# A change to a kernel

A Trainium2 kernel in raw Bass. Each change is traced through the code before it is run; then its result is given, and at the end why.

## The inputs

The reference program's inputs, by name, type and shape:

~~~text
x: float32 [6250, 64]
src: int32 [206250]
dst: int32 [206250]
edge_attr_16: float32 [206250, 16]
edge_attr_32: float32 [206250, 32]
L0_gnn_W1: float32 [80, 64]
L0_gnn_b1: float32 [64]
L0_gnn_Wres: float32 [64, 64]
L0_gnn_bres: float32 [64]
L1_gnn_Wq0: float32 [64, 64]
L1_gnn_bq0: float32 [64]
L1_gnn_Wk0: float32 [64, 64]
L1_gnn_bk0: float32 [64]
L1_gnn_Wv0: float32 [64, 64]
L1_gnn_bv0: float32 [64]
L1_gnn_We0: float32 [32, 64]
L1_gnn_Ws0: float32 [64, 64]
L1_gnn_bs0: float32 [64]
L1_gnn_Wq1: float32 [64, 64]
L1_gnn_bq1: float32 [64]
L1_gnn_Wk1: float32 [64, 64]
L1_gnn_bk1: float32 [64]
L1_gnn_Wv1: float32 [64, 64]
L1_gnn_bv1: float32 [64]
L1_gnn_We1: float32 [32, 64]
L1_gnn_Ws1: float32 [64, 64]
L1_gnn_bs1: float32 [64]
L1_gnn_Wq2: float32 [64, 64]
L1_gnn_bq2: float32 [64]
L1_gnn_Wk2: float32 [64, 64]
L1_gnn_bk2: float32 [64]
L1_gnn_Wv2: float32 [64, 64]
L1_gnn_bv2: float32 [64]
L1_gnn_We2: float32 [32, 64]
L1_gnn_Ws2: float32 [64, 64]
L1_gnn_bs2: float32 [64]
L1_gnn_prelu_a: float32 []
~~~

## The kernel

This version passes the check below. Parts that the changes do not touch are left out, as marked.

~~~python
import numpy as np
from contextlib import ExitStack
import concourse.bass as bass
# ... lines 4 to 9 stand in the diff
BIG = 1.0e30
EPS = 1e-5
T = 8
BE = 128 * T
W = 64
class Sizes:
    def __init__(self, n, e):
        self.n = n
        self.e = e
        self.blocks = -(-e // BE)
        self.blocks += self.blocks % 2
        self.tiles = -(-(n + 1 + W) // 128)
        self.nc = self.tiles * 128
        self.idle = n + 1
        self.smax = W + self.blocks + -(-(n + 1) // W) + 3
        assert self.idle + W <= self.nc and self.smax <= 512
class At:
    def __init__(self, i, c):
        self.i, self.c = i, c
    def __add__(self, d):
        return At(self.i, self.c + d)
    def __sub__(self, d):
        return At(self.i, self.c - d)
    @property
    def slot(self):
        return self.c % 3
    def times(self, k, add):
        return self.i * k + (self.c // 3 * k + add)
    def value(self):
        return self.i * 3 + self.c
def gnn_program(nc, z, a):
    ctx = ExitStack()
    with ctx:
        build(nc, z, a, ctx)
def build(nc, z, a, ctx):
    B, NCOL, NT, SM = z.blocks, z.nc, z.tiles, z.smax
    N = z.n
    def sb(name, shape, dt=F32):
        return ctx.enter_context(nc.sbuf_tensor(name, shape, dt))
    def pb(name, shape, dt=F32):
        return ctx.enter_context(nc.psum_tensor(name, shape, dt))
    def sem(name):
        return ctx.enter_context(nc.semaphore(name))
# ... lines 53 to 59 stand in the diff
    bd16 = sb("bd16", [128, T * 64])
    wkvq = sb("wkvq", [65, 3, 192])
    bd32 = sb("bd32", [128, 3, 256])
    wskip = sb("wskip", [65, 3, 64])
# ... lines 64 to 69 stand in the diff
    bf = sb("bf", [128, SM])
    tbl = sb("tbl", [128, 2, SM], I32)
    ntr = sb("ntr", [128, 1], I32)
    fl = sb("fl", [1, 2, B], I32)
    flf = sb("flf", [1, 2, B])
    wi = sb("wi", [1, 2, B], I32)
    pe_ = sb("pe_", [1, 4, B + 1])
    pcol = sb("pcol", [128, 2, 2])
    cmp_ = sb("cmp_", [128, 2, SM])
    dlh = sb("dlh", [128, 2, 128])
    ones = sb("ones", [128, 128])
# ... lines 81 to 125 stand in the diff
    def op(k, f, *waits):
        count[k] += 1
        def run(e):
            for s, v in waits:
                e.wait_ge(s, v)
            f(e).then_inc(done[k], 1)
        queue[k].append(run)
        return done[k], count[k]
    def dma(k, s, n, f, *waits):
        def run(e):
            for q, v in waits:
                e.wait_ge(q, v)
            f(e).then_inc(s, 16)
        queue[k].append(run)
        return s, n
    def last(k):
        return done[k], count[k]
    s_w = sem("s_w")
    nw = [0]
    def load(out, src, k="S"):
        nw[0] += 16
        dma(k, s_w, nw[0], lambda e, out=out, src=src: e.dma_start(out, src))
# ... lines 148 to 151 left out
    x_t = dma("S", s_x, 16, lambda e: e.dma_start(XR[:, :, :], a["x"].rearrange("(t p) c -> p t c", p=128)))
    dma("A", s_fl, 16, lambda e: e.dma_start(fl[:, 0, :], a["dst_first"]))
    fl_t = dma("A", s_fl, 32, lambda e: e.dma_start(fl[:, 1, :], a["dst_last"]))
    zb = op("V", lambda e: e.memset(bd16[:, :], 0.0))
    zb2 = op("V", lambda e: e.memset(bd32[:, :, :], 0.0))
    queue["S"].append(lambda e: e.wait_ge(*zb2))
    load(w1[0:64, :], a["W1"][0:64, :])
    load(w1[64:65, :], row(a["b1"], 1))
# ... lines 160 to 163 left out
    for l in range(3):
        for m, c in enumerate("kvq"):
            load(wkvq[0:64, l, 64 * m:64 * m + 64], a[f"W{c}{l}"])
            load(wkvq[64:65, l, 64 * m:64 * m + 64], row(a[f"b{c}{l}"], 1))
# ... lines 168 to 170 left out
        load(wskip[64:65, l, :], row(a[f"bs{l}"], 1))
    load(pra[:, :], a["prelu"].rearrange("(a m) -> a m", a=1).to_broadcast([64, 1]))
    w_t = (s_w, nw[0])
    op("G", lambda e: e.memset(ident[:, :], 0.0))
    op("G", lambda e: e.memset(cmat[:, :], 0.0))
    op("G", lambda e: e.memset(e0[:, :], 0.0))
    g0 = op("G", lambda e: e.memset(ones[:, :], 1.0))
    op("G", lambda e: e.affine_select(out=ident[:, :], in_=ident[:, :], compare_op=ALU.not_equal, fill=1.0,
                                      base=0, pattern=[[-1, 128]], channel_multiplier=1), g0)
    op("G", lambda e: e.affine_select(out=cmat[:, :], in_=cmat[:, :], compare_op=ALU.not_equal, fill=1.0,
                                      base=-127, pattern=[[128, W]], channel_multiplier=1))
# ... lines 182 to 188 stand in the diff
    v = op("V", lambda e: e.tensor_scalar(wi[:, 1, :], wi[:, 0, :], 6, None, ALU.arith_shift_right), v)
    v = op("V", lambda e: e.memset(pe_[:, :, :], 0.0), v)
    v = op("V", lambda e: e.memset(pe_[:, 3, :], 1.0), v)
    v = op("V", lambda e: e.tensor_copy(pe_[:, 0, 0:B], wi[:, 1, :]), v)
    v = op("V", lambda e: e.tensor_scalar(pe_[:, 0, 0:B], pe_[:, 0, 0:B], 1.0, None, ALU.add), v)
    v = op("V", lambda e: e.tensor_tensor_scan(pe_[:, 1, 1:B + 1], pe_[:, 3, 0:B], pe_[:, 0, 0:B], 0.0,
                                               ALU.mult, ALU.add), v)
    v = op("V", lambda e: e.scalar_tensor_tensor(pe_[:, 2, 0:B], pe_[:, 1, 0:B], -float(W), flf[:, 0, :],
                                                 ALU.mult, ALU.add), v)
    v = op("V", lambda e: e.tensor_tensor(pe_[:, 0, 0:B - 1], pe_[:, 2, 1:B], pe_[:, 2, 0:B - 1], ALU.subtract), v)
    v = op("V", lambda e: e.memset(pe_[:, 0, B - 1:B], 0.0), v)
    HB = B // 2
    for k in range(2):
        op("P", lambda e, k=k: e.matmul(pQ[0:HB, k:k + 1], pe_[:, 1, 1 + k:B + 1:2], ones[0:1, 0:1],
                                        start=True, stop=True), v, g_t)
        op("P", lambda e, k=k: e.matmul(pQ[0:HB, 2 + k:3 + k], pe_[:, 0, k:B:2], ones[0:1, 0:1],
                                        start=True, stop=True))
    p = op("P", lambda e: e.matmul(pQ[:, 4:5], ones[0:1, :], flf[:, 0, 0:1], start=True, stop=True))
    v = op("V", lambda e: e.tensor_copy(pcol[0:HB, :, :], pQ[0:HB, 0:4].rearrange("p (a b) -> p a b", a=2)), p)
    f0 = sb("f0", [128, 1])
    op("V", lambda e: e.tensor_copy(f0[:, :], pQ[:, 4:5]))
    for k in range(2):
        op("V", lambda e, k=k: e.tensor_scalar(cmp_[0:HB, k, :], iof[0:HB, :], pcol[0:HB, 0, k:k + 1], None,
                                               ALU.is_ge), v)
        v2 = op("V", lambda e, k=k: e.tensor_scalar(dlh[0:HB, k, :], ones[0:HB, :], pcol[0:HB, 1, k:k + 1], None,
                                                    ALU.mult))
    for k in range(2):
        op("P", lambda e, k=k: e.matmul(pS[:, 0:SM], ones[0:HB, :], cmp_[0:HB, k, :],
                                        start=k == 0, stop=k == 1), v2)
    for k in range(2):
        p = op("P", lambda e, k=k: e.matmul(pG[:, 0:SM], dlh[0:HB, k, :], cmp_[0:HB, k, :],
                                            start=k == 0, stop=k == 1))
    idle = float(z.idle)
    v = op("V", lambda e: e.scalar_tensor_tensor(bf[:, :], iof[:, :], float(W), pG[:, 0:SM], ALU.mult, ALU.add), p)
    v = op("V", lambda e: e.tensor_scalar(bf[:, :], bf[:, :], f0[:, 0:1], idle, ALU.add, ALU.min), v)
    v3 = op("V", lambda e: e.tensor_scalar(cmp_[:, 0, :], pS[:, 0:SM], float(B), idle, ALU.is_ge, ALU.mult), v)
# ... lines 225 to 247 stand in the diff
        s = op("A", lambda e: e.activation(st[:, 2, :], st[:, 1, :], ACT.Sqrt), v)
# ... lines 249 to 255 stand in the diff
            for j in range(m):
                w = [v, g_t] if c < 2 else [evs[c - 2]]
                pt = op("P", lambda e, c=c, j=j: e.transpose(bank[c % 2][0:64, 128 * j:128 * j + 128],
                                                             WK[:, 4 * c + j, :], ident[:, :]), *w)
            evs.append(op("A", lambda e, c=c, m=m: e.activation(
                hT[0:64, 512 * c:512 * c + 128 * m], bank[c % 2][0:64, 0:128 * m], ACT.Relu), pt))
# ... lines 262 to 270 stand in the diff
            for j in range(m):
                w = [evs[c // 2]] + ([free[c - 2]] if c >= 2 else [w_t])
                pt = op("P", lambda e, c=c, j=j: e.matmul(
# ... lines 274 to 293 stand in the diff
            n = min(512, NCOL - 512 * c)
            sl = slice(512 * c, 512 * c + n)
            wc = slice(0, n)
            buf = fbuf[:, 0, 0:n]
            buf2 = fbuf[:, 1, 0:n]
# ... lines 299 to 309 stand in the diff
            if kind == "mean":
                v = op("V", lambda e, buf=buf, sl=sl: e.tensor_scalar(hT[0:64, sl], buf, 0.0, None, ALU.max), v)
            elif kind == "mid":
                v = op("V", lambda e, buf=buf, buf2=buf2: e.tensor_scalar(buf2, buf, 0.0, pra[:, 0:1], ALU.min,
                                                                         ALU.mult), v)
                v = op("V", lambda e, buf=buf, buf2=buf2, sl=sl: e.scalar_tensor_tensor(
                    hT[0:64, sl], buf, 0.0, buf2, ALU.max, ALU.add), v)
            else:
                v = op("V", lambda e, buf=buf, sl=sl: e.tensor_copy(hT[0:64, sl], buf), v)
            op("V", lambda e, sl=sl: e.memset(acc[:, sl], 0.0))
            evs.append(v)
        return evs
    def add_rows(evs):
        bank = [pE[0], pE[1]]
        out = []
        for c in range(-(-NT // 8)):
            m = min(8, NT - 8 * c)
            for j in range(m):
                t = 8 * c + j
                w = [evs[t // 4]] + ([out[c - 2]] if c >= 2 else [])
                pt = op("P", lambda e, c=c, j=j, t=t: e.transpose(bank[c % 2][:, 64 * j:64 * j + 64],
                                                                  hT[0:64, 128 * t:128 * t + 128],
                                                                  ident[0:64, 0:64]), *w)
            out.append(op("V", lambda e, c=c, m=m: e.tensor_tensor(
                XR[:, 8 * c:8 * c + m, :], XR[:, 8 * c:8 * c + m, :],
                bank[c % 2][:, 0:64 * m].rearrange("p (t c) -> p t c", t=m), ALU.add), pt))
        return out
    spare = sem("spare")
    def edge_pass(name, kind, l, heads, start, qtab, kvtab, eat, ready):
# ... lines 339 to 360 stand in the diff
        s_g = [sem(f"{name}_g{u}") for u in range(3)]
        stage = {k: {o[2:]: o[0] for o in order[k]} for k in order}
        pos = {k: {o[2:]: n for n, o in enumerate(order[k])} for k in order}
# ... lines 364 to 371 stand in the diff
            e.sem_inc(spare, 1)
        def ge16(e, sems, per, s):
            e.wait_ge(sems[s.slot], s.times(16 * per, 16 * per))
        def v_O(e, s):
            u = s.slot
            ge16(e, s_i, 1, s)
            after(e, "P", "agg7", s - 3)
            return e.scalar_tensor_tensor(
                O[u][:, :, :], sdn[u][:, T:2 * T].unsqueeze(2).to_broadcast([128, T, W]),
                bf[:, bass.ds(s.value(), 1)],
                iof[:, 0:W].unsqueeze(1).to_broadcast([128, T, W]), ALU.subtract, ALU.is_equal)
# ... lines 383 to 389 stand in the diff
            if isinstance(s.i, int) and s.i == 0 and s.c == 0:
                return e.memset(cont[u][:, :], 0.0)
            return e.tensor_scalar(cont[u][:, :], sdn[before][:, 2 * T - 1:2 * T],
                                   bf[:, bass.ds(s.value(), 1)], None, ALU.is_equal)
        def v_kj(e, s):
            u = s.slot
            ge16(e, s_g, T, s)
            after(e, "P", "e1", s)
            after(e, "V", "alpha", s - 1)
            return e.tensor_tensor(kj[:, :, :], G[u][:, :, 0:64],
                                   pE[u][:, :].rearrange("p (j c) -> p j c", c=64), ALU.add)
        def v_vj(e, s):
            u = s.slot
            return e.tensor_tensor(vj[u][:, :, :], G[u][:, :, 64:128],
# ... lines 404 to 410 stand in the diff
            after(e, "V", "prod", s)
            return e.tensor_reduce(al[u][:, 0:H * T].rearrange("p (h j) -> p j h", h=H),
                                   kj[:, :, :].rearrange("p j (h c) -> p j h c", h=H), AX.X, ALU.add)
# ... lines 414 to 469 stand in the diff
            else:
# ... lines 471 to 478 stand in the diff
            if att:
                after(e, "V", "vj", s - 3)
                return e.matmul(pE[u][:, 0:256], ea[u][:, 0:128], bd32[:, l, :], start=True, stop=True)
            after(e, "A", "relu", s - 3)
            return e.matmul(pE[u][:, :], ea[u][:, 0:128], bd16[:, :], start=True, stop=False)
        def p_e1(e, s):
            u = s.slot
            return e.matmul(pE[u][:, 256:512], ea[u][:, 128:256], bd32[:, l, :], start=True, stop=True)
# ... lines 487 to 505 stand in the diff
            hold(e)
            return e.transpose(pAT[0:H * T, :], al[u][:, 0:H * T], ident[:, :])
        def p_Fb(e, s):
            after(e, "V", "scan", s)
            hold(e)
            return e.transpose(pFb[:, 0:H * T], Fs[0:H * T, :], ident[0:H * T, 0:H * T])
        def p_Mn(e, s, j):
# ... lines 513 to 526 stand in the diff
            if j == 0:
                if att:
                    after(e, "V", "vals", s)
                else:
# ... lines 531 to 581 stand in the diff
                    table[k][part](e, s, int(o[2 + len(part):])).then_inc(prog[k], 1)
# ... lines 583 to 589 stand in the diff
                    e.wait_ge(*w)
# ... lines 591 to 612 stand in the diff
                after(e, "A", "tb", s - 3)
                for h in range(2):
                    e.dma_start(dr[u][T * h:T * h + T, :],
                                a["dr"][bass.ds(b, 1)].rearrange("a p c -> (a p) c")).then_inc(s_l[u], 16)
        def sync(e):
            for w in ready:
# ... lines 619 to 626 stand in the diff
            ge16(e, s_i, 1, s)
            hold(e)
            after(e, "V", "vj", s - 3)
            hold(e)
            for j in range(T):
                e.indirect_dma_start(G[u][:, j, :], None, kvtab,
                                     bass.IndirectOffsetOnAxis(ap=sdn[u][:, j:j + 1], axis=0)).then_inc(s_g[u], 16)
        def pool(e):
            for w in ready:
# ... lines 636 to 643 stand in the diff
        queue["S"].append(sync)
# ... lines 645 to 662 stand in the diff
    o1 = dma("S", s_o, 16, lambda e: e.dma_start(
        a["out"][0:128 * full, :].rearrange("(t p) c -> p t c", p=128), XR[:, 0:full, :]), out[-1])
    if N % 128:
        o1 = dma("S", s_o, 32, lambda e: e.dma_start(a["out"][128 * full:N, :], XR[0:N % 128, full, :]))
    queue["S"].append(lambda e: e.wait_ge(*o1))
    block = ctx.enter_context(nc.Block())
    @block.sync
    def _(e):
        for f in queue["S"]:
            f(e)
    @block.gpsimd
    def _(e):
        for f in queue["G"]:
            f(e)
    @block.scalar
    def _(e):
        for f in queue["A"]:
# ... lines 680 to 685 left out
    def _(e):
        for f in queue["P"]:
            f(e)
def layout(x, src, dst, edge_attr_16, edge_attr_32, z):
# ... lines 690 to 695 left out
    s[:z.e] = src
# ... lines 697 to 702 left out
    out["sdn"] = np.ascontiguousarray(np.concatenate([s3, d3, nx], axis=1).transpose(0, 2, 1))
# ... lines 704 to 716 left out
def arrays_of(inputs, z):
    out = layout(*(np.asarray(inputs[k]) for k in ("x", "src", "dst", "edge_attr_16", "edge_attr_32")), z)
# ... lines 719 to 725 left out
def kernel(**inputs):
    import concourse.bacc as bacc
    from concourse.bass_utils import run_bass_kernel_spmd
    z = Sizes(inputs["x"].shape[0], inputs["src"].shape[0])
    arrays = arrays_of(inputs, z)
    nc = bacc.Bacc("TRN2", target_bir_lowering=False, num_devices=1)
    a = {k: nc.dram_tensor(f"in_{k}", v.shape, mybir.dt.from_np(v.dtype), kind="ExternalInput").ap()
         for k, v in arrays.items()}
    a["out"] = nc.dram_tensor("out_0", (z.n, 64), F32, kind="ExternalOutput").ap()
# ... lines 735 to 737 left out
~~~

## The check

Each version is built for the chip and then run in the instruction-level simulator with its race detector on. The run must end, and the outputs must be finite and agree with the reference within bounds. A version can fail by a data race, a semaphore race, a deadlock, NaN or inf, wrong values, a read of memory that it has not written, or a refusal by the build. The simulator fills memory that was never written with NaN and refuses most reads of bytes that still belong to an earlier tile.

## Change 1, to the kernel above

~~~diff
--- before.py
+++ after.py
@@ -4,6 +4,7 @@
 from concourse import mybir
 F32 = mybir.dt.float32
 I32 = mybir.dt.int32
+BF16 = mybir.dt.bfloat16
 ALU = mybir.AluOpType
 ACT = mybir.ActivationFunctionType
 AX = mybir.AxisListType
@@ -53,7 +54,8 @@
     XR = sb("XR", [128, NT, 64])
     WK = sb("WK", [128, NT, 64])
     hT = sb("hT", [65, NCOL])
-    acc = sb("acc", [128, NCOL])
+    acc = sb("acc", [66, NCOL])
+    SQ = sb("SQ", [128, NT, 64])
     st = sb("st", [128, 4, NT])
     w1 = sb("w1", [65, 64])
     wr = sb("wr", [65, 64])
@@ -64,6 +66,9 @@
     pra = sb("pra", [64, 1])
     ident = sb("ident", [128, 128])
     cmat = sb("cmat", [128, W])
+    cmb = sb("cmb", [128, W], BF16)
+    idb = sb("idb", [128, 128], BF16)
+    sel = sb("sel", [66, 2, 64])
     e0 = sb("e0", [64, 1])
     ioi = sb("ioi", [128, SM], I32)
     iof = sb("iof", [128, SM])
@@ -81,45 +86,52 @@
     n3 = sb("n3", [1, 2, SM])
     fbuf = sb("fbuf", [64, 2, 512])
     stg = sb("stg", [128, 2, 4, 192])
+    stq = sb("stq", [128, 2, 4, 192], BF16)
+    rq = sb("rq", [128, 4, 64])
     G = [sb(f"G{u}", [128, T, 128]) for u in range(3)]
     sdn = [sb(f"sdn{u}", [128, 3 * T], I32) for u in range(3)]
     ea = [sb(f"ea{u}", [128, 256]) for u in range(3)]
     dr = [sb(f"dr{u}", [16, 128], I32) for u in range(3)]
-    qw = [sb(f"qw{u}", [W, 64]) for u in range(3)]
+    qw = [sb(f"qw{u}", [W, 192], BF16) for u in range(3)]
     O = [sb(f"O{u}", [128, T, W]) for u in range(3)]
-    OTs = [sb(f"OTs{u}", [W, T, 128]) for u in range(3)]
+    Ob = [sb(f"Ob{u}", [128, T, W], BF16) for u in range(3)]
+    OTs = [sb(f"OTs{u}", [W, T, 128], BF16) for u in range(3)]
     kj = sb("kj", [128, T, 64])
     vj = [sb(f"vj{u}", [128, T, 64]) for u in range(3)]
-    vals = [sb(f"vals{u}", [128, T, 128]) for u in range(3)]
+    vals = [sb(f"vals{u}", [128, T, 66]) for u in range(3)]
     al = [sb(f"al{u}", [128, 2 * T]) for u in range(3)]
     tb = [sb(f"tb{u}", [16, 128]) for u in range(3)]
-    flg = sb("flg", [16, 128])
+    flg = [sb(f"flg{u}", [16, 128]) for u in range(3)]
     Fs = sb("Fs", [16, 128])
-    fw = [sb(f"fw{u}", [128, T, 4]) for u in range(3)]
+    fw = [sb(f"fw{u}", [128, T, 8], BF16) for u in range(3)]
     cont = [sb(f"cont{u}", [128, 1]) for u in range(3)]
-    cr = sb("cr", [128, 4])
+    cr = sb("cr", [128, 8], BF16)
+    fm = sb("fm", [128, T, 2])
     pbm = sb("pbm", [W, T + 1])
     X = sb("X", [W, 2, T + 1])
-    Mm = sb("Mm", [W, 4])
+    Mm = sb("Mm", [W, 2])
+    Mb = sb("Mb", [W, 8], BF16)
+    X1 = sb("X1", [W, 2, T + 1])
+    d1 = sb("d1", [128, T, 2])
     df = sb("df", [W, 2])
-    fb = sb("fb", [W, 128])
+    fb = sb("fb", [W, 66])
     dd = sb("dd", [128, T, 2])
     pE = [pb(f"pE{u}", [128, T * 64]) for u in range(3)]
-    pOT = pb("pOT", [W, T * 128])
+    pOT = pb("pOT", [W, T * 128], BF16)
+    pY = pb("pY", [128, 512])
     pQ = pb("pQ", [128, 512])
-    pY = pOT[:, 0:512]
     pS = pb("pS", [128, 512])
     pG = pb("pG", [128, 512])
     pAT = pS[0:16, 0:128]
     pFb = pS[:, 128:144]
-    pMn = pS[0:W, 160:160 + 4 * (T + 1)]
-    pMe = pS[:, 200:200 + 4 * T]
-    pFac = pG[:, 64:65]
-    def dram(name, shape):
-        return nc.dram_tensor(name, shape, F32, kind="Internal").ap()
-    PT = dram("PT", [NCOL, 64])
+    pMn = pS[0:W, 160:160 + 5 * (T + 1)]
+    pMe = pS[:, 256:256 + 5 * T]
+    pFac = pG[0:66, 64:65]
+    def dram(name, shape, dt=F32):
+        return nc.dram_tensor(name, shape, dt, kind="Internal").ap()
+    PT = dram("PT", [NCOL, 192], BF16)
     KV = [dram(f"KV{l}", [NCOL, 128]) for l in range(3)]
-    QT = [dram(f"QT{l}", [NCOL, 64]) for l in range(3)]
+    QT = [dram(f"QT{l}", [NCOL, 192], BF16) for l in range(3)]
     queue = {k: [] for k in "VAPGS"}
     done = {k: sem(f"done_{k}") for k in "VAPG"}
     count = dict.fromkeys("VAPG", 0)
@@ -182,7 +194,17 @@
     op("G", lambda e: e.affine_select(out=e0[:, :], in_=e0[:, :], compare_op=ALU.not_equal, fill=1.0,
                                       base=0, pattern=[[1, 1]], channel_multiplier=1))
     op("G", lambda e: e.iota(ioi[:, :], pattern=[[1, SM]], base=0, channel_multiplier=0))
+    op("G", lambda e: e.memset(sel[:, :, :], 1.0))
+    gs = last("G")
+    op("G", lambda e: e.affine_select(out=sel[:, 0, :], in_=sel[:, 0, :], compare_op=ALU.is_equal, fill=0.0,
+                                      base=-64, pattern=[[0, 64]], channel_multiplier=1), gs)
+    op("G", lambda e: e.affine_select(out=sel[:, 1, :].rearrange("p (a b) -> p a b", a=2),
+                                      in_=sel[:, 1, :].rearrange("p (a b) -> p a b", a=2),
+                                      compare_op=ALU.is_equal, fill=0.0,
+                                      base=-64, pattern=[[-1, 2], [0, 32]], channel_multiplier=1), gs)
     g_t = last("G")
+    op("V", lambda e: e.tensor_copy(cmb[:, :], cmat[:, :]), g_t)
+    op("V", lambda e: e.tensor_copy(idb[:, :], ident[:, :]), g_t)
     io_t = op("V", lambda e: e.tensor_copy(iof[:, :], ioi[:, :]), g_t)
     op("V", lambda e: e.tensor_copy(flf[:, :, :], fl[:, :, :]), fl_t)
     v = op("V", lambda e: e.tensor_tensor(wi[:, 0, :], fl[:, 1, :], fl[:, 0, :], ALU.subtract))
@@ -225,23 +247,23 @@
     v = op("V", lambda e: e.tensor_tensor(bf[:, :], bf[:, :], cmp_[:, 0, :], ALU.max), v3)
     op("V", lambda e: e.tensor_copy(tbl[:, 1, :], bf[:, :]), v)
     op("V", lambda e: e.tensor_scalar(tbl[:, 0, :], pS[:, 0:SM], float(B - 1), None, ALU.min))
-    v = op("V", lambda e: e.tensor_scalar(n3[:, 0, :], iof[0:1, :], 3.0, 2.0, ALU.mult, ALU.add))
+    v = op("V", lambda e: e.tensor_scalar(n3[:, 0, :], iof[0:1, :], 3.0, 3.0, ALU.mult, ALU.add))
     v = op("V", lambda e: e.tensor_scalar(n3[:, 0, :], n3[:, 0, :], pe_[:, 1, B:B + 1], None, ALU.is_le), v)
     v = op("V", lambda e: e.tensor_reduce(n3[:, 1, 0:1], n3[:, 0, :], AX.X, ALU.add), v)
     t_t = op("V", lambda e: e.tensor_copy(ntr[0:1, :], n3[:, 1, 0:1]), v)
     op("V", lambda e: e.memset(hT[64:65, :], 1.0))
     op("V", lambda e: e.memset(pMe, 0.0))
-    op("V", lambda e: e.memset(flg[:, :], 0.0))
     op("V", lambda e: e.memset(acc[:, :], 0.0))
     for u in range(3):
-        op("V", lambda e, u=u: e.memset(vals[u][:, :, 64:128], 1.0))
+        op("V", lambda e, u=u: e.memset(flg[u][:, :], 0.0))
+        op("V", lambda e, u=u: e.memset(vals[u][:, :, 64:66], 1.0))
     def norm_rows(xt):
         bank = [pQ, pY]
         v = op("V", lambda e: e.tensor_reduce(st[:, 0, :], XR[:, :, :], AX.X, ALU.add), xt)
         v = op("V", lambda e: e.tensor_scalar(st[:, 0, :], st[:, 0, :], 1.0 / 64, None, ALU.mult), v)
         v = op("V", lambda e: e.tensor_tensor(WK[:, :, :], XR[:, :, :], st[:, 0, :].unsqueeze(2).to_broadcast(
             [128, NT, 64]), ALU.subtract), v)
-        sq = acc[:, 0:NT * 64].rearrange("p (t c) -> p t c", c=64)
+        sq = SQ[:, :, :]
         v = op("V", lambda e: e.tensor_tensor(sq, WK[:, :, :], WK[:, :, :], ALU.mult), v)
         v = op("V", lambda e: e.tensor_reduce(st[:, 1, :], sq, AX.X, ALU.add), v)
         v = op("V", lambda e: e.tensor_scalar(st[:, 1, :], st[:, 1, :], 1.0 / 64, EPS, ALU.mult, ALU.add), v)
@@ -249,7 +271,6 @@
         v = op("V", lambda e: e.reciprocal(st[:, 3, :], st[:, 2, :]), s)
         v = op("V", lambda e: e.tensor_tensor(WK[:, :, :], WK[:, :, :], st[:, 3, :].unsqueeze(2).to_broadcast(
             [128, NT, 64]), ALU.mult), v)
-        op("V", lambda e: e.memset(acc[:, 0:NT * 64], 0.0))
         evs = []
         for c in range(-(-NT // 4)):
             m = min(4, NT - 4 * c)
@@ -262,9 +283,10 @@
         return evs
     s_t = [sem(f"s_t{l}") for l in range(2)]
     nt = [0, 0]
-    def tables(evs, lhs_n, weights, outs):
+    def tables(evs, lhs_n, weights, kv, qt):
         bank = [pE[0], pE[1]]
-        free = []
+        free, qs = [], []
+        nt0 = nt[0]
         for c in range(-(-NT // 2)):
             m = min(2, NT - 2 * c)
             g = (c // 2) % 2
@@ -274,20 +296,37 @@
                     bank[c % 2][:, lhs_n * j:lhs_n * j + lhs_n], hT[:, 256 * c + 128 * j:256 * c + 128 * j + 128],
                     weights, start=True, stop=True), *w)
             w = [pt] + ([(s_t[g], nt[g])] if c % 2 == 0 and nt[g] else [])
+            if c % 2 == 0 and len(qs) > 1:
+                w.append(qs[-2])
             ev = op("A", lambda e, c=c, m=m, g=g: e.activation(
                 stg[:, g, 2 * (c % 2):2 * (c % 2) + m, 0:lhs_n],
                 bank[c % 2][:, 0:lhs_n * m].rearrange("p (t c) -> p t c", t=m), ACT.Copy), *w)
             free.append(ev)
             if c % 2 == 1 or 2 * c + m >= NT:
                 t0, tn = 4 * (c // 2), min(4, NT - 4 * (c // 2))
-                for tab, c0, cn in outs:
+                if kv is not None:
                     nt[g] += 16
-                    dma("S", s_t[g], nt[g], lambda e, tab=tab, t0=t0, tn=tn, g=g, c0=c0, cn=cn: e.dma_start(
-                        tab[128 * t0:128 * (t0 + tn), :].rearrange("(t p) c -> p t c", p=128),
-                        stg[:, g, 0:tn, c0:c0 + cn]), ev)
+                    dma("S", s_t[g], nt[g], lambda e, t0=t0, tn=tn, g=g: e.dma_start(
+                        kv[128 * t0:128 * (t0 + tn), :].rearrange("(t p) c -> p t c", p=128),
+                        stg[:, g, 0:tn, 0:128]), ev)
+                src = stg[:, g, 0:tn, lhs_n - 64:lhs_n]
+                hi, mi, lo = (stq[:, g, 0:tn, 64 * k:64 * k + 64] for k in range(3))
+                rr = rq[:, 0:tn, :]
+                w = [ev] + ([(s_t[g], nt[g] - 16 * (kv is not None))] if c > 3 or nt0 else [])
+                v = op("V", lambda e, a=hi, b=src: e.tensor_copy(a, b), *w)
+                v = op("V", lambda e, a=rr, b=src, c_=hi: e.tensor_tensor(a, b, c_, ALU.subtract), v)
+                v = op("V", lambda e, a=mi, b=rr: e.tensor_copy(a, b), v)
+                v = op("V", lambda e, a=lo, b=rr, c_=mi: e.tensor_tensor(a, b, c_, ALU.subtract), v)
+                qs.append(v)
+                nt[g] += 16
+                dma("S", s_t[g], nt[g], lambda e, t0=t0, tn=tn, g=g: e.dma_start(
+                    qt[128 * t0:128 * (t0 + tn), :].rearrange("(t p) c -> p t c", p=128),
+                    stq[:, g, 0:tn, :]), v)
         return [(s_t[0], nt[0]), (s_t[1], nt[1])]
-    def fold(kind, l, vt):
+    def fold(kind, l, rows):
         bank = [pQ, pY]
+        bank2 = [pS, pG]
+        vt = op("V", lambda e: e.memset(pbm[:, :], 0.0))
         evs = []
         lhs = wr[:, :] if kind == "mean" else wskip[:, l, :]
         for c in range(-(-NCOL // 512)):
@@ -299,11 +338,15 @@
             w = [w_t, vt] if c < 2 else [evs[c - 2]]
             pt = op("P", lambda e, c=c, sl=sl, n=n: e.matmul(bank[c % 2][0:64, 0:n], lhs, hT[:, sl],
                                                              start=True, stop=True), *w)
+            pd = op("P", lambda e, c=c, sl=sl, n=n: e.matmul(bank2[c % 2][0:64, 0:n], sel[0:rows, rows - 65, :],
+                                                             acc[0:rows, sl], start=True, stop=True))
             v = last("V")
             if kind == "mean":
-                v = op("V", lambda e, sl=sl, buf=buf: e.tensor_scalar(buf, acc[64:128, sl], 1.0, None, ALU.max), vt, v)
+                v = op("V", lambda e, c=c, n=n, buf=buf: e.tensor_scalar(buf, bank2[c % 2][0:64, 0:n], 1.0, None,
+                                                                         ALU.max), vt, v, pd)
             else:
-                v = op("V", lambda e, sl=sl, buf=buf: e.tensor_scalar(buf, acc[64:128, sl], 1e-16, None, ALU.add), vt, v)
+                v = op("V", lambda e, c=c, n=n, buf=buf: e.tensor_scalar(buf, bank2[c % 2][0:64, 0:n], 1e-16, None,
+                                                                         ALU.add), vt, v, pd)
             v = op("V", lambda e, buf=buf: e.reciprocal(buf, buf), v)
             v = op("V", lambda e, buf=buf, sl=sl: e.tensor_tensor(buf, acc[0:64, sl], buf, ALU.mult), v)
             v = op("V", lambda e, buf=buf, c=c, n=n: e.tensor_tensor(buf, buf, bank[c % 2][0:64, 0:n], ALU.add), v, pt)
@@ -339,22 +382,25 @@
         H, C = heads, 64 // heads
         scale = 1.0 / float(np.sqrt(np.float32(C)))
         att = kind == "att"
+        AR = 64 + H
         if att:
             order = {
-                "V": ["B flag", "B scan", "A O", "A last", "A cont", "B fw", "B cr", "A kj", "B pbm", "B X",
-                      "B Mm", "B df", "A vj", "A prod", "B d", "A alpha", "B vals", "B facc", "B acc"],
-                "P": ["B aT", "A e0", "A e1", "B Fb"] + [f"A OT{m}" for m in range(T)]
-                     + [f"B Mn{j}" for j in range(T + 1)] + [f"A q{j}" for j in range(T)]
-                     + [f"B Me{j}" for j in range(T)] + ["B fac"] + [f"B agg{j}" for j in range(T)],
-                "A": ["A tb", "A OTs", "B fb", "B w"],
+                "V": ["B scan", "A O", "C facc", "C acc", "B fm", "B fhi", "B flo", "B cr", "A kj", "B pbm",
+                      "B X1", "B X", "B Mm", "B Mhi", "B Mlo", "B df", "A vj", "B d1", "B d", "A prod",
+                      "A alpha", "B vals", "A last", "A cont", "A flag"],
+                "P": ["B Fb", "A e0", "A e1"] + [f"A OT{m}" for m in range(T)]
+                     + [f"B Mn{j}" for j in range(T + 1)] + [f"A q{j}" for j in range(3 * T)]
+                     + [f"B Me{j}" for j in range(T)] + ["A aT", "B fac"] + [f"B agg{j}" for j in range(T)],
+                "A": ["A tb", "A Ob", "A OTs", "B fb", "B fbw", "B w"],
             }
         else:
             order = {
-                "V": ["A O", "B acc"],
+                "V": ["A O", "C acc"],
                 "P": [f"A OT{m}" for m in range(T)] + [f"B agg{j}" for j in range(T)]
-                     + ["A e0"] + [f"A q{j}" for j in range(T)],
-                "A": ["A OTs", "A relu"],
+                     + ["A e0"] + [f"A q{j}" for j in range(3 * T)],
+                "A": ["A Ob", "A OTs", "A relu"],
             }
+        lead = {"A": 1, "B": 0, "C": -1}
         prog = {k: sem(f"{name}_{k}") for k in "VPA"}
         s_i = [sem(f"{name}_i{u}") for u in range(3)]
         s_l = [sem(f"{name}_l{u}") for u in range(3)]
@@ -364,8 +410,8 @@
         K = {k: len(order[k]) for k in order}
         NL = 4 if att else 2
         def val(k, o, s):
-            t1 = s + 1 if stage[k][o] == "B" else s
-            return (t1 + 3).times(3 * K[k], 0) + (t1.c % 3) * K[k] + pos[k][o] + 1
+            t4 = s + (4 - lead[stage[k][o]])
+            return t4.times(3 * K[k], 0) + (t4.c % 3) * K[k] + pos[k][o] + 1
         def after(e, k, o, s):
             e.wait_ge(prog[k], val(k, o, s))
         def hold(e):
@@ -383,7 +429,7 @@
         def v_last(e, s):
             u = s.slot
             after(e, "P", f"Mn{T}", s - 3)
-            return e.tensor_tensor(fw[u][:, :, H:H + 1], sdn[u][:, T:2 * T].unsqueeze(2),
+            return e.tensor_tensor(fw[u][:, :, 2 * H:2 * H + 1], sdn[u][:, T:2 * T].unsqueeze(2),
                                    sdn[u][:, 2 * T:3 * T].unsqueeze(2), ALU.not_equal)
         def v_cont(e, s):
             u, before = s.slot, (s - 1).slot
@@ -404,7 +450,7 @@
                                    pE[u][:, :].rearrange("p (j c) -> p j c", c=64), ALU.add)
         def v_prod(e, s):
             after(e, "V", "kj", s)
-            after(e, "P", "q7", s)
+            after(e, "P", "q23", s)
             return e.tensor_tensor(kj[:, :, :], kj[:, :, :], pQ[:, :].rearrange("p (j c) -> p j c", c=64), ALU.mult)
         def v_alpha(e, s):
             u = s.slot
@@ -414,56 +460,79 @@
         def v_flag(e, s):
             u = s.slot
             after(e, "A", "tb", s)
-            after(e, "V", "scan", s - 1)
-            return e.tensor_tensor(flg[0:H * T, 1:128], tb[u][0:H * T, 0:127], tb[u][0:H * T, 1:128], ALU.subtract)
+            return e.tensor_tensor(flg[u][0:H * T, 1:128], tb[u][0:H * T, 0:127], tb[u][0:H * T, 1:128],
+                                   ALU.subtract)
         def v_scan(e, s):
+            u = s.slot
             after(e, "V", "flag", s)
             after(e, "P", "aT", s)
-            return e.tensor_tensor_scan(Fs[0:H * T, :], flg[0:H * T, :], pAT[0:H * T, :], -BIG, ALU.add, ALU.max)
-        def v_fw(e, s):
+            return e.tensor_tensor_scan(Fs[0:H * T, :], flg[u][0:H * T, :], pAT[0:H * T, :], -BIG, ALU.add, ALU.max)
+        def v_fm(e, s):
             u = s.slot
             after(e, "P", "Fb", s)
             after(e, "V", "last", s)
-            return e.tensor_tensor(fw[u][:, :, 0:H], pFb[:, 0:H * T].rearrange("p (h j) -> p j h", h=H),
-                                   fw[u][:, :, H:H + 1].to_broadcast([128, T, H]), ALU.mult)
+            return e.tensor_tensor(fm[:, :, 0:H], pFb[:, 0:H * T].rearrange("p (h j) -> p j h", h=H),
+                                   fw[u][:, :, 2 * H:2 * H + 1].to_broadcast([128, T, H]), ALU.mult)
+        def v_fhi(e, s):
+            after(e, "V", "fm", s)
+            return e.tensor_copy(fw[s.slot][:, :, 0:H], fm[:, :, 0:H])
+        def v_flo(e, s):
+            u = s.slot
+            after(e, "V", "fhi", s)
+            return e.tensor_tensor(fw[u][:, :, H:2 * H], fm[:, :, 0:H], fw[u][:, :, 0:H], ALU.subtract)
+        NM = 2 * H + 1
+        pmn = pMn[:, 0:(T + 1) * NM].rearrange("p (j h) -> p j h", h=NM)
+        pme = pMe[:, 0:T * NM].rearrange("p (j h) -> p j h", h=NM)
         def v_cr(e, s):
             u = s.slot
             after(e, "V", "cont", s)
-            return e.tensor_scalar(cr[:, 0:H + 1], pMe[:, (T - 1) * (H + 1):T * (H + 1)], cont[u][:, 0:1], None,
-                                   ALU.mult)
-        pmn = pMn[:, 0:(T + 1) * (H + 1)].rearrange("p (j h) -> p j h", h=H + 1)
-        pme = pMe[:, 0:T * (H + 1)].rearrange("p (j h) -> p j h", h=H + 1)
+            return e.tensor_scalar(cr[:, 0:NM], pme[:, T - 1, :], cont[u][:, 0:1], None, ALU.mult)
         def v_pbm(e, s):
             after(e, "P", f"Mn{T}", s)
-            after(e, "V", "X", s - 1)
-            return e.tensor_scalar(pbm[:, :], pmn[:, :, H], -1.0, BIG, ALU.add, ALU.mult)
+            return e.tensor_scalar(pbm[:, :], pmn[:, :, 2 * H], -1.0, BIG, ALU.add, ALU.mult)
+        def v_X1(e, s):
+            after(e, "V", "pbm", s)
+            return e.tensor_tensor(X1[:, 0:H, :], pmn[:, :, 0:H].rearrange("p j h -> p h j"),
+                                   pbm[:, :].unsqueeze(1).to_broadcast([W, H, T + 1]), ALU.add)
         def v_X(e, s):
-            after(e, "V", "pbm", s)
-            return e.tensor_tensor(X[:, 0:H, :], pmn[:, :, 0:H].rearrange("p j h -> p h j"),
-                                   pbm[:, :].unsqueeze(1).to_broadcast([W, H, T + 1]), ALU.add)
+            after(e, "V", "X1", s)
+            return e.tensor_tensor(X[:, 0:H, :], pmn[:, :, H:2 * H].rearrange("p j h -> p h j"),
+                                   X1[:, 0:H, :], ALU.add)
         def v_Mm(e, s):
             after(e, "V", "X", s)
             return e.tensor_reduce(Mm[:, 0:H], X[:, 0:H, :], AX.X, ALU.max)
+        def v_Mhi(e, s):
+            after(e, "V", "Mm", s)
+            return e.tensor_copy(Mb[:, 0:H], Mm[:, 0:H])
+        def v_Mlo(e, s):
+            after(e, "V", "Mhi", s)
+            return e.tensor_tensor(Mb[:, H:2 * H], Mm[:, 0:H], Mb[:, 0:H], ALU.subtract)
         def v_df(e, s):
-            after(e, "V", "Mm", s)
+            after(e, "A", "fbw", s - 1)
             return e.tensor_tensor(df[:, 0:H], X[:, 0:H, T], Mm[:, 0:H], ALU.subtract)
+        def v_d1(e, s):
+            u = s.slot
+            after(e, "P", f"Me{T - 1}", s)
+            return e.tensor_tensor(d1[:, :, 0:H], al[u][:, 0:H * T].rearrange("p (h j) -> p j h", h=H),
+                                   pme[:, :, 0:H], ALU.subtract)
         def v_d(e, s):
-            u = s.slot
-            after(e, "P", "Me7", s)
-            return e.tensor_tensor(dd[:, :, 0:H], al[u][:, 0:H * T].rearrange("p (h j) -> p j h", h=H),
-                                   pme[:, :, 0:H], ALU.subtract)
+            after(e, "V", "d1", s)
+            return e.tensor_tensor(dd[:, :, 0:H], d1[:, :, 0:H], pme[:, :, H:2 * H], ALU.subtract)
         def v_vals(e, s):
             u = s.slot
             after(e, "A", "w", s)
             after(e, "V", "vj", s)
-            return e.tensor_tensor(vals[u][:, :, 0:64], vj[u][:, :, :], vals[u][:, :, 64:128], ALU.mult)
+            return e.tensor_tensor(
+                vals[u][:, :, 0:64].rearrange("p j (h c) -> p j h c", h=H),
+                vj[u][:, :, :].rearrange("p j (h c) -> p j h c", h=H),
+                vals[u][:, :, 64:64 + H].unsqueeze(3).to_broadcast([128, T, H, C]), ALU.mult)
         base_of = {}
         def v_facc(e, s):
             base_of[s.c] = e.value_load(tbl[0:1, 1, bass.ds(s.value(), 1)], min_val=0, max_val=z.idle)
             after(e, "P", "agg7", s)
             after(e, "V", "acc", s - 1)
-            c = acc[:, bass.ds(base_of[s.c], 1)]
-            return e.tensor_scalar(c, c, pFac, None, ALU.mult)
+            c = acc[0:AR, bass.ds(base_of[s.c], 1)]
+            return e.tensor_scalar(c, c, pFac[0:AR, :], None, ALU.mult)
         def v_acc(e, s):
             if att:
                 after(e, "V", "facc", s)
@@ -471,8 +540,8 @@
                 base_of[s.c] = e.value_load(tbl[0:1, 1, bass.ds(s.value(), 1)], min_val=0, max_val=z.idle)
                 after(e, "V", "acc", s - 1)
             after(e, "P", "agg7", s)
-            c = acc[:, bass.ds(base_of[s.c], W)]
-            return e.tensor_tensor(c, c, pG[:, 0:64], ALU.add)
+            c = acc[0:AR, bass.ds(base_of[s.c], W)]
+            return e.tensor_tensor(c, c, pG[0:AR, 0:64], ALU.add)
         def p_e0(e, s):
             u = s.slot
             ge16(e, s_l, NL, s)
@@ -487,19 +556,18 @@
         def p_OT(e, s, m):
             u = s.slot
             if m == 0:
-                after(e, "V", "O", s)
-                after(e, "A", "OTs", s - 1)
+                after(e, "A", "Ob", s)
                 hold(e)
-            return e.transpose(pOT[:, 128 * m:128 * m + 128], O[u][:, m, :], ident[:, :])
-        def p_q(e, s, j):
-            u = s.slot
-            if j == 0:
+            return e.transpose(pOT[:, 128 * m:128 * m + 128], Ob[u][:, m, :], idb[:, :])
+        def p_q(e, s, n):
+            u = s.slot
+            j, k = n // 3, n % 3
+            if n == 0:
                 after(e, "A", "OTs", s)
-                if att:
-                    after(e, "V", "prod", s - 1)
+                hold(e)
             out = pQ if att else pE[u]
-            return e.matmul(out[:, 64 * j:64 * j + 64], OTs[u][:, j, :], qw[u][:, :],
-                            start=att, stop=att or j == T - 1)
+            return e.matmul(out[:, 64 * j:64 * j + 64], OTs[u][:, j, :], qw[u][:, 64 * k:64 * k + 64],
+                            start=att and k == 0, stop=k == 2 if att else n == 3 * T - 1)
         def p_aT(e, s):
             u = s.slot
             after(e, "V", "alpha", s)
@@ -513,14 +581,16 @@
             u = s.slot
             if j == 0:
                 after(e, "V", "cr", s)
-            lhs = cmat[:, :] if j == T else O[u][:, j, :]
-            rhs = cr[:, 0:H + 1] if j == T else fw[u][:, j, 0:H + 1]
+                hold(e)
+            lhs = cmb[:, :] if j == T else Ob[u][:, j, :]
+            rhs = cr[:, 0:NM] if j == T else fw[u][:, j, 0:NM]
             return e.matmul(pmn[:, j, :], lhs, rhs, start=True, stop=True)
         def p_Me(e, s, j):
             u = s.slot
             if j == 0:
-                after(e, "V", "Mm", s)
-            return e.matmul(pme[:, j, :], OTs[u][:, j, :], Mm[:, 0:H + 1],
+                after(e, "V", "Mlo", s)
+                hold(e)
+            return e.matmul(pme[:, j, :], OTs[u][:, j, :], Mb[:, 0:NM],
                             start=True, stop=True)
         def p_agg(e, s, j):
             u = s.slot
@@ -531,51 +601,57 @@
                     after(e, "A", "relu", s)
                 if not att:
                     after(e, "V", "acc", s - 1)
-            return e.matmul(pG[:, 0:64], vals[u][:, j, :], O[u][:, j, :], start=j == 0, stop=j == T - 1)
+            return e.matmul(pG[0:AR, 0:64], vals[u][:, j, 0:AR], O[u][:, j, :], start=j == 0, stop=j == T - 1)
         def p_fac(e, s):
-            after(e, "A", "fb", s)
+            after(e, "A", "fbw", s)
             after(e, "V", "acc", s - 1)
-            return e.matmul(pFac, fb[:, :], e0[:, :], start=True, stop=True)
+            return e.matmul(pFac[0:AR, :], fb[:, 0:AR], e0[:, :], start=True, stop=True)
         def a_tb(e, s):
             u = s.slot
             ge16(e, s_l, NL, s)
             after(e, "V", "flag", s - 3)
             return e.activation(tb[u][0:H * T, :], dr[u][0:H * T, :], ACT.Identity, scale=BIG)
+        def a_Ob(e, s):
+            u = s.slot
+            after(e, "V", "O", s)
+            after(e, "P", f"Mn{T}" if att else "OT7", s - 3)
+            return e.activation(Ob[u][:, :, :], O[u][:, :, :], ACT.Copy)
         def a_OTs(e, s):
             u = s.slot
             after(e, "P", "OT7", s)
-            after(e, "P", "Me7" if att else "q7", s - 3)
+            after(e, "P", "Me7" if att else "q23", s - 3)
             return e.activation(OTs[u][:, :, :], pOT[:, :].rearrange("p (a b) -> p a b", a=T), ACT.Copy)
         def a_fb(e, s):
             after(e, "V", "df", s)
             after(e, "P", "fac", s - 1)
             return e.activation(
-                fb[:, :].rearrange("p (a h c) -> p a h c", a=2, h=H),
-                df[:, 0:H].unsqueeze(1).unsqueeze(3).to_broadcast([64, 2, H, C]), ACT.Exp, scale=scale)
+                fb[:, 0:64].rearrange("p (h c) -> p h c", h=H),
+                df[:, 0:H].unsqueeze(2).to_broadcast([W, H, C]), ACT.Exp, scale=scale)
+        def a_fbw(e, s):
+            return e.activation(fb[:, 64:64 + H], df[:, 0:H], ACT.Exp, scale=scale)
         def a_w(e, s):
             u = s.slot
             after(e, "V", "d", s)
             after(e, "P", "agg7", s - 3)
-            return e.activation(vals[u][:, :, 64:128].rearrange("p j (h c) -> p j h c", h=H),
-                                dd[:, :, 0:H].unsqueeze(3).to_broadcast([128, T, H, C]), ACT.Exp, scale=scale)
+            return e.activation(vals[u][:, :, 64:64 + H], dd[:, :, 0:H], ACT.Exp, scale=scale)
         def a_relu(e, s):
             u = s.slot
-            after(e, "P", "q7", s)
+            after(e, "P", "q23", s)
             after(e, "P", "agg7", s - 3)
             return e.activation(vals[u][:, :, 0:64], pE[u][:, :].rearrange("p (j c) -> p j c", c=64), ACT.Relu)
-        table = {"V": dict(O=v_O, last=v_last, cont=v_cont, kj=v_kj, vj=v_vj, prod=v_prod, alpha=v_alpha,
-                           flag=v_flag, scan=v_scan, fw=v_fw, cr=v_cr, pbm=v_pbm, X=v_X, Mm=v_Mm, df=v_df,
+        table = {"V": dict(fm=v_fm, fhi=v_fhi, flo=v_flo, X1=v_X1, Mhi=v_Mhi, Mlo=v_Mlo, d1=v_d1, O=v_O, last=v_last, cont=v_cont, kj=v_kj, vj=v_vj, prod=v_prod, alpha=v_alpha,
+                           flag=v_flag, scan=v_scan, cr=v_cr, pbm=v_pbm, X=v_X, Mm=v_Mm, df=v_df,
                            d=v_d, vals=v_vals, facc=v_facc, acc=v_acc),
                  "P": dict(e0=p_e0, e1=p_e1, OT=p_OT, q=p_q, aT=p_aT, Fb=p_Fb, Mn=p_Mn, Me=p_Me, agg=p_agg,
                            fac=p_fac),
-                 "A": dict(tb=a_tb, OTs=a_OTs, fb=a_fb, w=a_w, relu=a_relu)}
+                 "A": dict(tb=a_tb, OTs=a_OTs, Ob=a_Ob, fb=a_fb, fbw=a_fbw, w=a_w, relu=a_relu)}
         def emit(e, k, t, stages):
             for n, o in enumerate(order[k]):
                 if o[0] not in stages:
                     e.wait_ge(prog[k], (t + 4).times(3 * K[k], 0) + (t + 4).c % 3 * K[k] + n)
                     e.sem_inc(prog[k], 1)
                     continue
-                s = t if o[0] == "B" else t + 1
+                s = t + lead[o[0]]
                 f = table[k].get(o[2:])
                 if f is None:
                     part = o[2:].rstrip("0123456789")
@@ -583,7 +659,7 @@
                 else:
                     f(e, s).then_inc(prog[k], 1)
         def count_of(e):
-            return e.value_load(ntr[0:1, 0:1], min_val=1, max_val=(SM - 1) // 3)
+            return e.value_load(ntr[0:1, 0:1], min_val=1, max_val=(SM - 2) // 3)
         def engine(k):
             def run(e):
                 for w in start[k]:
@@ -591,22 +667,24 @@
                 e.sem_inc(prog[k], 3 * K[k])
                 n = count_of(e)
                 emit(e, k, At(0, -1), "A")
+                emit(e, k, At(0, 0), "AB")
                 with e.Fori(0, n) as i:
-                    for c in range(3):
-                        emit(e, k, At(i, c), "AB")
-                emit(e, k, At(n, 0), "B")
+                    for c in (1, 2, 3):
+                        emit(e, k, At(i, c), "ABC")
+                emit(e, k, At(n, 1), "BC")
+                emit(e, k, At(n, 2), "C")
                 e.wait_ge(prog[k], val_end(k, n))
                 hold(e)
             return run
         def val_end(k, n):
-            return n * (3 * K[k]) + 5 * K[k]
+            return n * (3 * K[k]) + 7 * K[k]
         def loads(e, s):
             u = s.slot
             b = e.value_load(tbl[0:1, 0, bass.ds(s.value(), 1)], min_val=0, max_val=B - 1)
             base = e.value_load(tbl[0:1, 1, bass.ds(s.value(), 1)], min_val=0, max_val=z.idle)
             after(e, "V", "cont" if att else "O", s - 2 if att else s - 3)
             e.dma_start(sdn[u][:, :], a["sdn"][bass.ds(b, 1)].rearrange("a p c -> (a p) c")).then_inc(s_i[u], 16)
-            after(e, "P", "q7", s - 3)
+            after(e, "P", "q23", s - 3)
             e.dma_start(ea[u][:, 0:eat.shape[2]], eat[bass.ds(b, 1)].rearrange("a p c -> (a p) c")).then_inc(s_l[u], 16)
             e.dma_start(qw[u][:, :], qtab[bass.ds(base, W), :]).then_inc(s_l[u], 16)
             if att:
@@ -619,8 +697,9 @@
                 e.wait_ge(*w)
             n = count_of(e)
             loads(e, At(0, 0))
+            loads(e, At(0, 1))
             with e.Fori(0, n) as i:
-                for c in (1, 2, 3):
+                for c in (2, 3, 4):
                     loads(e, At(i, c))
         def gathers(e, s):
             u = s.slot
@@ -636,8 +715,9 @@
                 e.wait_ge(*w)
             n = count_of(e)
             gathers(e, At(0, 0))
+            gathers(e, At(0, 1))
             with e.Fori(0, n) as i:
-                for c in (1, 2, 3):
+                for c in (2, 3, 4):
                     gathers(e, At(i, c))
         for k in "VPA":
             queue[k].append(engine(k))
@@ -645,18 +725,18 @@
         if att:
             queue["G"].append(pool)
     evs = norm_rows(x_t)
-    ready = tables(evs, 64, w1[:, :], [(PT, 0, 64)])
+    ready = tables(evs, 64, w1[:, :], None, PT)
     vt = last("V")
     edge_pass("m", "mean", 0, 1, {"V": [t_t], "P": [w_t, vt], "A": [t_t]}, PT, None, a["ea16"], ready + [t_t])
-    evs = fold("mean", 0, last("V"))
+    evs = fold("mean", 0, 65)
     out = add_rows(evs)
     evs = norm_rows(out[-1])
     for l in range(3):
-        ready = tables(evs, 192, wkvq[:, l, :], [(KV[l], 0, 128), (QT[l], 128, 64)])
-        vt = op("V", lambda e: e.memset(Mm[:, :], 1.0))
+        ready = tables(evs, 192, wkvq[:, l, :], KV[l], QT[l])
+        vt = op("V", lambda e: e.memset(Mb[:, :], 1.0))
         edge_pass(f"a{l}", "att", l, 2 if l < 2 else 1, {"V": [], "P": [vt], "A": [vt]},
                   QT[l], KV[l], a["ea32"], ready + [t_t])
-        evs = fold("mid" if l < 2 else "last", l, last("V"))
+        evs = fold("mid" if l < 2 else "last", l, 66 if l < 2 else 65)
     out = add_rows(evs)
     s_o = sem("s_o")
     full = N // 128
~~~

### Trace

**Step 1. Hunks in order.**
- Buffers: `acc` becomes 66 rows. `SQ`, `cmb`, `idb`, `sel`, `stq`, `rq`, `Ob`, `fm`, `X1`, `d1` and `Mb` are new. `qw`, `OTs`, `fw` and `cr` become bf16, `vals` becomes 66 wide, and `flg` gets three slots.
- PSUM: `pOT` is bf16, `pY` has its own bank, `pMn`/`pMe` are five columns per tile, `pFac` has 66 rows.
- Setup: `sel` is built, `cmb`/`idb` are cast, the trip count uses `3.0, 3.0`.
- `norm_rows` uses `SQ`, and one `acc` memset goes.
- `tables` splits q three ways, with waits on `s_t` and `qs`.
- `fold` gets denominators by matmul into `pS`/`pG`.
- Edge pass: new orders, a C stage, hi/lo operations, changed waits.
- Emission, `val`, `val_end`, loads and gathers run at new depths.

**Step 2. PSUM space and operands.** `pE` takes 3 banks, `pOT` 1024 × 2 B = 2 KiB takes one, and `pY`, `pQ`, `pS`, `pG` one each: 8 in all. In `pS`, `pMn` ends at 160+45 = 205 and `pMe` covers 256 to 296, without overlap. `Ob`, `idb` and `pOT` are all bf16, as the Trainium skill asks of a transpose, which writes the input dtype. Mn, Me and q pair bf16 with bf16; agg, fac and pd pair fp32 with fp32. `v_X` and `v_d` have one PSUM tensor each, since `X1` and `d1` are in SBUF. The SBUF total depends on N and is not added up here; apart from `SQ`, growth is roughly cancelled by smaller `vals` and `OTs`.

**Step 3. Trip count.** Let S be the number of windows. `n3` counts j with 3j+3 <= S, so n = S//3. A starts at s = 0 (t = -1), then s = 1 (t = 0); the last loop step t = 3n runs A on 3n+1. B finishes at t = 3n+1, C at 3n+2. Windows 0..3n+1 are 3n+2 in number: S = 3k gives 3k+2, 3k+1 gives 3k+2, 3k+2 gives 3k+2. All are covered. The bound `(SM - 2) // 3` keeps 3n+1 <= SM-1. Loads do 0, 1, then 2..4 up to 3(n-1)+4 = 3n+1, which matches.

**Step 4. Semaphore values.** Is `val` right for C? A has t4 = s+3, B s+4, C s+5, each t+4. At t = -1, t4 = 3 starts at 3K, equal to the initial increment. The final t = 3n+2 ends at n·3K + 6K + K, equal to `val_end`. For s = 0, `after(e, "V", "acc", s - 1)` names the C place at t = 0, which `emit` increments as a skip. The numbers agree.

**Step 5. Deadlock in the attention pass, middle step t.** V scan needs flag and aT from t-1. O needs agg7 of two steps earlier, and facc needs agg7 of t-1. P Fb follows scan; fm follows Fb; OT follows Ob, which follows O. Mn follows cr; q follows OTs; Me follows Mlo. d1 follows Me7, prod follows q23, aT follows alpha. fac needs fbw, which needs df, placed before d1. vals needs w, which needs d; agg needs vals. Each arrow points to something that can already run, and flag needs only tb, first on A. No cycle exists.
At t = -1, q and aT do not need B work.
The mean pass: O(t+1) needs agg7(t-2), agg(t) needs relu(t) from the previous step and acc(t-1), acc(t-1) needs agg7(t-1). It advances.

**Step 6. Removed waits.** `p_OT` loses the wait on OTs(s-1). Can it overwrite `pOT` early? It waits for Ob(s), and the counter reaches that value only after OTs(s-1) has incremented earlier in A's order. Covered.
`p_q` loses prod(s-1): P passes Mn only after cr of step t, whose count includes prod and alpha of t-1. In the mean pass q goes to `pE[u]`, guarded by `after(e, "A", "relu", s - 3)` in e0.
`v_df` drops Mm, but Mlo waited for Mhi, which waited for Mm. `v_flag` drops scan(s-1), and `flg[u]` was last used three windows earlier. `v_pbm` waits for Mn8, behind cr, so X1(s-1) is counted.

**Step 7. Collisions in `pS` and `pG`.** The skill makes any two engines on one bank and quadrant collide, even at different columns. aT waits for alpha, and V places d1 and d before alpha. After aT nothing writes `pS` until Fb, which waits for scan. Mn waits for cr, which follows fm, so `pFb` and `pMe` have been read. Me waits for Mlo, after pbm, X1 and X. Between Mlo and `Me7`, V runs df and vj, neither in `pS`. On `pG`, fac waits for acc(s-1), and facc waits for agg7. The bank is never shared in time.

**Step 8. SBUF hazards of the new buffers.** `Ob[u]` is rewritten after Mn8(s-3), or OT7(s-3) in the mean pass. `OTs[u]` waits for Me7 or q23 of s-3. `fw[u]`: last waits for Mn8(s-3). `cr` and `Mb` are rewritten after V consumed Mn8 or Me7 of the previous window. `dd` is rewritten after vals(s-1) waited for w(s-1). `fb`: a_fb waits for fac(s-1); fbw follows on A after fb's waits, and df waits for fbw(s-1). `sdn[u]` in loads waits for cont(s-2), the last reader of slot s-3; kj(s-3) had already waited for the gathers. `qw`/`ea` wait for q23(s-3), after e0 and e1; OTs there also lies behind tb, so the `s_l` waits are past. All closed.

**Step 9. `tables`.** Can `stg[g]` be overwritten while V splits it? At c = 4, `qs[-2]` is group 0, the same g; across layers `s_t[g]` includes the QT store, itself after the split. V's wait `nt[g] - 16 * (kv is not None)` names stores before this group. A already waited for that amount before `ev`, so the new KV increment cannot stand in for an old one. `rq` is reused after a counted V wait. For the first mean groups no old store exists.

**Step 10. Fold.** `sel[:, 0]` is 1 where p = 64; `sel[:, 1]` picks row 64 for columns 0–31, row 65 for 32–63. Rows 65 and 66 select index 0 and 1, matching AR. P's first pd waits for `vt`, after V's drained pass; c >= 2 waits for evs[c-2]. `acc` is cleared after that chain waited for pd, so dropping the memset in `norm_rows` leaves zeros.

**Step 11. Values and initial reads.** At s = 0, cr multiplies `pMe` by zero; the setup memset and later fold writes leave it finite. `Mb[:, 2H]` is 1 from each layer's memset. q uses three bf16 parts, about 24 bits. The hi/lo maximum needs only consistency: Mm is the sum of two bf16 parts and splits back exactly, and the shift cancels. Absent nodes give -1e30, finite in bf16. `cr` in bf16 holds one-hot selections of bf16 values, so nothing is lost where it is used.

**Step 12. Weighing.** No fault follows. The riskiest access is PE rewriting `pOT` without the old OTs wait, closed by `after(e, "A", "Ob", s)`, whose count includes the preceding OTs. Left over are the SBUF space, not added up, and the omitted builder rules. A pass is the forecast.

Verdict before the run: it passes the check (chance of passing: 75 in 100).

### Result

The version passed the check.

## Why change 1 passed

A near version failed with a data race:

~~~text
PsumBankConflict: PSUM bank conflict (core 0): DVE READ(pE1) and the earlier PE WRITE(pE1) both use PSUM bank 1, partitions 0-31, and nothing orders them: the earlier instruction is PE instruction #8474 and engine DVE is only synchronized with PE instructions through #8458.
Prior Instruction I-8147 :  PE Matmult wait:S[done_V]>=125 out=[dt.float32@pE1_set+448:[[512, 128], [1, 64]]] in=[dt.float32@ident_set:[[128, 64], [1, 64]], dt.float32@hT_set+1920:[[6400, 64], [1, 128]]] start_tensor_calc=True stop_tensor_calc=True is_transpose=True tile_size=(64, 128) tile_position=(0, 0)  update:S[done_P]++1
[cut]
~~~

From that version to this one:

~~~diff
--- before.py
+++ after.py
@@ -326,5 +326,5 @@
     def fold(kind, l, rows):
         bank = [pQ, pY]
-        bank2 = [pE[1], pE[2]]
+        bank2 = [pS, pG]
         vt = op("V", lambda e: e.memset(pbm[:, :], 0.0))
         evs = []
~~~

The most fragile choice is where `fold` puts its denominators: `bank2 = [pS, pG]`. Directly after the mean and last folds, PE runs the transposes of `add_rows` into `pE[0]` and `pE[1]`. They wait only for `evs[t // 4]` (and, from c = 2 on, `out[c - 2]`), so the first 16 of them, t = 0 to 15, do not wait for the final fold chunk. `pS` and `pG` are touched by neither `add_rows` nor `tables`, so PE may run ahead while DVE still reads denominators there.

The near version used `[pE[1], pE[2]]`. The message gives hT a row of 6400, hence 13 chunks, and chunk 12 puts its denominator in `pE[1]`. The blamed PE write reads hT at 1920 and writes pE1 at 448: t = 15, c = 1, j = 7, which needs only `evs[3]`. DVE is synchronized through #8458 and the write is #8474. Those are 16 instructions, exactly t = 0 to 15 if #8458 is the chunk 12 `pd`. The DVE read is therefore likely chunk 12's denominator read; the message does not identify it further.

The deciding rule: by the Trainium skill two engines may not touch one PSUM bank and quadrant at once, and by the message the fault is that both engines use one bank and quadrant and nothing orders them.

On a chip. No chip run of this version is shown, and a pass in the simulator leaves that open.

The trace in hindsight. The forecast was right. Steps 5 to 8 carried it, since the edge pass holds most of the altered waits; their order counts and slot distances recount correctly. Step 10 is the gap: it followed `pd`, `vt` and `evs[c-2]` inside `fold`, but never asked what PE does after the last `pd`, which is the place the near run broke. Step 7 covered `pS` and `pG` only within the edge pass. The pass settles step 2's doubt about SBUF space and step 12's about omitted builder rules, for this build and simulator run. No step relied on guessed left-out lines.

To carry over. When a change gives a loop a new PSUM bank, follow the writing engine past the loop's end: check that the next phase either avoids that bank or waits for the loop's last reader, not just an earlier chunk.
